# A change to a kernel

A Trainium2 kernel in raw Bass. Each change is traced through the code before it is run; then its result is given, and at the end why.

## The inputs

From the reference program:

~~~python
kernel_name = 'mk_vit_tower_postln_d1_tok_img768_r4_59afe6'
~~~

The reference program's inputs, by name, type and shape:

~~~text
x: float32 [4, 3, 128, 128]
L0_tok_W: float32 [256, 192]
L0_tok_b: float32 [192]
L0_attn_ln_w: float32 [192]
L0_attn_ln_b: float32 [192]
L0_attn_in_proj_w: float32 [768, 192]
L0_attn_conv_w: float32 [384, 1, 4]
L0_attn_conv_b: float32 [384]
L0_attn_x_proj_w: float32 [140, 384]
L0_attn_dt_proj_w: float32 [384, 12]
L0_attn_dt_proj_b: float32 [384]
L0_attn_A_log: float32 [384, 64]
L0_attn_D: float32 [384]
L0_attn_out_proj_w: float32 [192, 384]
L0_ffn_router_w: float32 [64, 192]
L0_ffn_w_gate: float32 [64, 192, 64]
L0_ffn_w_up: float32 [64, 192, 64]
L0_ffn_w_down: float32 [64, 64, 192]
~~~

## The kernel

This version passes the check below. Parts that the changes do not touch are left out, as marked.

~~~python
from contextlib import ExitStack
import concourse.bass as bass
from concourse import mybir
F32 = mybir.dt.float32
BF16 = mybir.dt.bfloat16
I32 = mybir.dt.int32
ALU = mybir.AluOpType
ACT = mybir.ActivationFunctionType
NB = 4
T = 192
TT = 96
E = 192
EK = 96
NC = 3
N = 64
R = 12
CONV = 4
PAIRS = 32
# ... lines 19 to 21 left out
GROUPS = N // G4
STEPS = NC * GROUPS
SLOTS = 2 * STEPS
W = G4 * T
TA = 128
TB = T - TA
# ... lines 28 to 44 stand in the diff
    cheb = np.polynomial.Chebyshev.fit(at, np.log1p(at) / at, DEG, domain=[0, 1])
    return [float(c) for c in cheb.convert(kind=np.polynomial.Polynomial).coef]
def where(s):
# ... lines 48 to 54 stand in the diff
        return each * (2 * c + e + 1)
    return each * (2 * NC + 2 * (G - 1) + e + 1)
# ... lines 57 to 67 left out
        self.engine, self.sem, self.n = engine, sem, 0
# ... lines 69 to 74 left out
def vit_mamba_moe(nc, x, tok_w, tok_b, ln_w, ln_b, in_w, conv_w, conv_b, xp_w, dtp_w, dtp_b, a_log, d_skip, out_w,
                  router_w, wgu, wd, ident, out):
    with ExitStack() as ctx:
# ... lines 78 to 91 left out
        dtw = sb("dtw", [R, NC * 128])
# ... lines 93 to 114 left out
        dtr = sb("dtr", [R, T])
# ... lines 116 to 125 left out
        res = sb("res", [TT, 2, E])
# ... lines 127 to 137 left out
        ores = sb("ores", [TT, 2, E])
# ... lines 139 to 155 left out
        pYa, pYb, pM, pF = bank("pYa"), bank("pYb"), bank("pM"), bank("pF")
# ... lines 157 to 182 left out
        def front_bank(b, spare):
            return spare if b == 0 else pF
# ... lines 185 to 190 left out
        def turns(b):
            return [(0,), (1,), (2,)] if b == 0 else [(0, 1), (2,)]
# ... lines 193 to 198 left out
        def _(sp):
# ... lines 200 to 203 left out
            def load_c(G):
                b, g = G // GROUPS, G % GROUPS
                sp.wait_ge(s["c_out"], 16 * (b + 1))
                if G >= CB:
                    sp.wait_ge(s["hc_done"], NC * (G - CB + 1))
                src = c_dram[b % 2, g * G4:(g + 1) * G4, :].rearrange("(o r) t -> o (r t)", o=1).to_broadcast([128, W])
                sp.dma_start(cb[:, G % CB, :], src).then_inc(s[f"c_loaded{G % CB}"], 16)
            def load_gu(kk):
                if kk >= ER:
                    sp.wait_ge(s["gu_done"], kk - ER + 1)
                sp.dma_start(gu_w[:, kk % ER].rearrange("p k g c -> p (k g c)"),
                             wgu[:, kk % PAIRS, :]).then_inc(s[f"gu_loaded{kk % ER}"], 16)
            def load_dn(kk):
                if kk >= ER:
                    sp.wait_ge(s["dn_done"], kk - ER + 1)
                sp.dma_start(dn_w[:, kk % ER, :], wd[:, kk % PAIRS, :]).then_inc(s[f"dn_loaded{kk % ER}"], 16)
            def load_rw(b, g):
                if b * 8 + g >= 2:
                    sp.wait_ge(s["hm_ready"], b * PAIRS + 4 * (g - 2) + 4)
                for e2 in range(2):
                    at = e2 * 32 + g * 4
                    src = rw_dram[b % 2, at:at + 4, :].rearrange("(o r) t -> o (r t)", o=1).to_broadcast([64, 4 * T])
                    sp.dma_start(rwb[e2 * 64:e2 * 64 + 64, g % 2].rearrange("p r t -> p (r t)"),
                                 src).then_inc(s[f"rwb_loaded{g % 2}"], 16)
# ... lines 228 to 247 stand in the diff
                kk = mb * PAIRS + k
                if k % 4 == 0 and 4 <= k < 28:
                    load_rw(mb, k // 4 + 1)
                if kk + ER < NB * PAIRS:
                    load_gu(kk + ER)
                if kk + ER - 1 < NB * PAIRS:
                    load_dn(kk + ER - 1)
            load_x(0)
            load_weights(sp, True)
            for kk in range(ER):
                load_gu(kk)
            for kk in range(ER - 1):
                load_dn(kk)
            store_c(0)
            for G in range(C_LEAD):
                load_c(G)
            for b in range(NB):
# ... lines 265 to 267 left out
                if b > 0:
                    beside.append(Background(tail(b - 1)))
                if b + 1 < NB:
                    beside.append(Background(front(b + 1)))
                for st in range(STEPS):
# ... lines 273 to 280 stand in the diff
                        w.upto(2 * st + 1)
                for w in beside:
                    w.rest()
            Background(tail(NB - 1)).rest()
            Background(store(NB - 2)).rest()
            for k in range(PAIRS):
                experts(NB - 1, k)
            Background(store(NB - 1)).rest()
            sp.wait_ge(s["stored"], 16 * NB)
        @block.tensor
# ... lines 291 to 297 stand in the diff
                    pe.wait_ge(s["uT_copied"], 3 * b)
                if b > 1:
                    pe.wait_ge(s["rwT_ready"], b - 1)
                for t in range(2):
                    for k in range(2):
# ... lines 303 to 309 stand in the diff
                    for t in range(2):
# ... lines 311 to 330 stand in the diff
                    pe.wait_ge(s["xs_ready"], xs_count(b))
                for c in range(NC):
                    if b == 0:
# ... lines 334 to 339 stand in the diff
                for c in range(NC):
                    pe.matmul(o[:, 448:512], xs[:, p, c, TA:], xpw[:, c, R:R + N], start=(c == 0), stop=(c == 2))
                for c in range(NC):
# ... lines 343 to 367 stand in the diff
                    pe.wait_ge(s["uT_copied"], 3 * b + 2)
                for c in cs:
                    o, at = turned_bank(b, c), (c - cs[0]) * 256
                    for r in range(2):
                        mm = pe.matmul(o[:, at + r * 128:at + r * 128 + 128], u[:, c, r * TA:r * TA + 128], idn[:, 0:128],
                                       start=True, stop=True, is_transpose=True)
                mm.then_inc(s["uT_done"], len(cs))
            def in_proj(o, g):
                for m in range(2):
                    for k in range(2):
                        mm = pe.matmul(o[:, m * T:(m + 1) * T], inw[:, k, (g * 2 + m) * 128:(g * 2 + m + 1) * 128],
                                       hnT[:, k, :], start=(k == 0), stop=(k == 1))
                mm.then_inc(s["in_done"], 1)
            def out_proj(b, chunks):
                for c in chunks:
                    pe.wait_ge(s["y_taken"], 3 * b + c + 1)
                    for t in range(2):
                        mm = pe.matmul(pF[0:TT, t * E:(t + 1) * E], yg[:, c, t * TT:(t + 1) * TT], outw[:, c, :],
# ... lines 386 to 420 stand in the diff
                pe.wait_ge(s["dT_act"], spread_before(G, c, e, 3))
                if at >= XS:
                    pe.wait_ge(s["scan_done"], at - XS + 1)
                o, ch = pX[at % XS], slice(c * 128, (c + 1) * 128)
# ... lines 425 to 429 left out
            def add_y(v, e):
                b, (g, c) = v // STEPS, where(v % STEPS)
                if e == 0:
                    pe.wait_ge(s["hc_done"], v + 1)
                    if b == 0 and g == 0 and c == 0:
                        pe.wait_ge(s["bt_ready"], 3)
                        pe.wait_ge(s["uT_copied"], 2)
                    if g == 0 and b > 0:
                        pe.wait_ge(s["yT_copied"], 3 * (b - 1) + (3 if c == 2 else 2))
                first, last = (g == 0 and e == 0 and c != 1), (g == GROUPS - 1 and e == 1)
                for a in range(2):
                    pe.matmul(y_sum[c][:, 0:128], hc[:, v % HC, e, 0:TA, a], idn[:, 0:128], start=(first and a == 0),
                              stop=(last and a == 1), is_transpose=True, skip_group_check=True)
                mm = pe.matmul(y_sum[c][:, 128:256], hc[:, v % HC, e, TA:T, :].rearrange("p t a -> p (t a)"), idn[:, 0:128],
                               start=False, stop=last, is_transpose=True, skip_group_check=True)
                if e == 1:
                    mm.then_inc(s["y_added"], 1)
            def back_y(b, cs):
                pe.wait_ge(s["yT_copied"], 3 * b + cs[-1] + 1)
                if b == 0:
                    pe.wait_ge(s["skip_ready"], 3)
                if b == NB - 1:
                    pe.wait_ge(s["scan_done"], 2 * NB * STEPS)
                    pe.wait_ge(s["hm2_done"], (NB - 1) * PAIRS)
                elif cs[0] == 2:
                    pe.wait_ge(s["y_taken"], 3 * b + 2)
                else:
                    pe.wait_ge(s["uT_copied"], 3 * (b + 2))
                for c in cs:
                    o = back_tile(b, c)
                    pe.matmul(o, dskip[:, c, :], xs[:, b % 2, c, 0:T], start=True, stop=False, skip_group_check=True)
                    pe.matmul(o[:, TA:T], yT[:, c, 128:256], idn[:, 128:128 + TB], start=False, stop=True,
                              skip_group_check=True)
                    mm = pe.matmul(o[:, 0:TA], yT[:, c, 0:128], idn[:, 0:128], start=False, stop=True,
                                   is_transpose=True, skip_group_check=True)
                mm.then_inc(s["y_back"], len(cs))
            def gate_up(mb, k, g):
                kk = mb * PAIRS + k
                o = gate_bank(mb, k)
                if g == 0:
                    pe.wait_ge(s["h1T_ready"], mb + 1)
                    pe.wait_ge(s[f"gu_loaded{kk % ER}"], 16 * (kk // ER + 1))
                    if mb == NB - 1 and k < ALONE:
                        pe.wait_ge(s["hm2_done"], mb * PAIRS)
                    elif mb == NB - 1:
                        pe.wait_ge(s["hm2_done"], kk - ALONE + 1)
                    elif kk >= GS:
                        pe.wait_ge(s["hm2_done"], kk - GS + 1)
                for c in range(2):
                    mm = pe.matmul(o[:, g * 256:g * 256 + T], gu_w[:, kk % ER, c, g, :], h1T[:, mb % 2, c, :],
                                   start=(c == 0), stop=(c == 1))
                if g == 1:
                    mm.then_inc(s["gu_done"], 1)
            def down(mb, k):
                kk = mb * PAIRS + k
                pe.wait_ge(s[f"dn_loaded{kk % ER}"], 16 * (kk // ER + 1))
                pe.wait_ge(s["hm_ready"], kk + 1)
                if k == 0 and mb > 0:
                    pe.wait_ge(s["sum_taken"], mb)
                for t in range(2):
                    mm = pe.matmul(pM[0:TT, t * E:(t + 1) * E], hm[:, kk % MR, t * TT:(t + 1) * TT], dn_w[:, kk % ER, :],
                                   start=(k == 0 and t == 0), stop=(k == PAIRS - 1), skip_group_check=True)
                mm.then_inc(s["dn_done"], 1)
            Background(front(0)).rest()
            turn_u(0, (0,))
            spread(0, 0)
            spread(0, 1)
            turn_u(0, (1,))
            for b in range(NB):
                beside = []
                if b > 0:
                    beside.append(Background(tail(b - 1)))
                if b + 1 < NB:
# ... lines 503 to 543 stand in the diff
                down(NB - 1, k)
                if k + ALONE < PAIRS:
                    gate_up(NB - 1, k + ALONE, 0)
                    gate_up(NB - 1, k + ALONE, 1)
        @block.scalar
        def _(act):
            def normalised(kind, dst, src, ready):
                for t in range(2):
                    act.activation(dst[:, t, :], src[:, t, :], ACT.Identity, bias=nmr[kind][:, t:t + 1],
# ... lines 553 to 564 stand in the diff
                    act.wait_ge(s["in_done"], 3 * b)
                o = front_bank(b, pG[0])
                for k in range(2):
                    act.activation(hnT[:, k, :], o[0:EK, k * T:(k + 1) * T], ACT.Identity, bias=lnb[:, k:k + 1],
                                   scale=lnw[:, k:k + 1]).then_inc(s["hnT_ready"], 1)
# ... lines 570 to 589 stand in the diff
                    o = front_bank(b, pYa)[:, 0:T] if c == 0 else pF[:, (c - 1) * T:c * T]
                    act.activation(vabs[:, c, :], o, ACT.Abs, bias=dtb[:, c:c + 1]).then_inc(s["vabs_ready"], 1)
                    act.activation(vmax[:, c, :], o, ACT.Relu, bias=dtb[:, c:c + 1]).then_inc(s["vmax_ready"], 1)
                    act.wait_ge(s["vabs_ready"], 3 * b + c + 1)
# ... lines 594 to 600 stand in the diff
                    yield SLOTS + 20
                    z_tanh_0(b)
                    z_tanh_12(b)
            def copy_bc(b):
                o = front_bank(b, pYb)
# ... lines 606 to 609 left out
                act.activation(bt[:, b % 2, 0:N], o[:, 384:448], ACT.Copy, scale=0.5).then_inc(s["bt_ready"], 1)
                for r in range(2):
                    rows = slice(r * 64, r * 64 + 64)
                    act.activation(bt[rows, b % 2, N:], o[rows, 448:512].rearrange("p (j a) -> p j a", a=2)[:, :, r],
                                   ACT.Copy, scale=0.5).then_inc(s["bt_ready"], 1)
            def copy_uT(b, cs):
                act.wait_ge(s["uT_done"], 3 * b + cs[-1] + 1)
                o, n = turned_bank(b, cs[0]), len(cs)
                act.activation(uT[:, b % 2, :, cs[0] * 128:(cs[-1] + 1) * 128].rearrange("p a (c d) -> p c a d", c=n),
                               o[:, 0:n * 256].rearrange("p (c a d) -> p c a d", c=n, a=2),
                               ACT.Copy).then_inc(s["uT_copied"], n)
            def z_tanh_0(b):
# ... lines 622 to 624 left out
                act.activation(zth[:, 0, :], front_bank(b, pG[0])[:, T:2 * T], ACT.Tanh, scale=0.5).then_inc(s["z_tanh"], 1)
            def z_tanh_12(b):
                act.wait_ge(s["in_done"], 3 * b + 3)
                act.activation(zth[:, 1:3, :], pair(front_bank(b, pM)), ACT.Tanh, scale=0.5).then_inc(s["z_tanh"], 1)
            def conv_tanh(b):
                if b > 0:
                    act.wait_ge(s["xs_ready"], xs_count(b - 1))
                for c0, c1 in xs_groups(b):
                    act.wait_ge(s["conv_ready"], 3 * b + c1)
# ... lines 634 to 660 stand in the diff
                normalised("finish", outb, ores, "out_ready")
            def decay(v):
                b, (g, c) = v // STEPS, where(v % STEPS)
                if g == 0:
                    act.wait_ge(s["u_ready"], 3 * b + c + 1)
# ... lines 666 to 671 left out
            def scale_u(G, e, ch):
                b, g = G // GROUPS, G % GROUPS
                act.wait_ge(s["uT_copied"], 3 * b + ch.stop // 128)
                act.wait_ge(s["bt_ready"], 3 * b + 3)
# ... lines 676 to 684 left out
            def copy_yT(b, cs):
                act.wait_ge(s["y_added"], b * STEPS + (GROUPS - 1) * NC + cs[-1] + 1)
                if b > 0:
                    act.wait_ge(s["y_back"], 3 * (b - 1) + cs[-1] + 1)
                o = pYa[:, :] if cs == (0, 1) else pYb[:, 0:256]
                act.activation(yT[:, cs[0]:cs[-1] + 1, :], o.rearrange("p (c d) -> p c d", c=len(cs)),
                               ACT.Copy).then_inc(s["yT_copied"], len(cs))
            def gate_tanh(mb, k):
                kk = mb * PAIRS + k
                act.wait_ge(s["gu_done"], kk + 1)
                if kk >= MR:
                    act.wait_ge(s["hm1_done"], kk - MR + 1)
                act.activation(gth[:, kk % MR, :], gate_bank(mb, k)[:, 0:T], ACT.Tanh, scale=0.5).then_inc(s["g_tanh"], 1)
# ... lines 698 to 711 left out
            first.upto(SLOTS)
# ... lines 713 to 719 left out
            for b in range(NB):
                beside = []
                if b > 1:
                    beside.append(Background(finish(b - 2)))
                if b > 0:
                    beside.append(Background(tail(b - 1)))
                if b + 1 < NB:
                    beside.append(Background(front(b + 1)))
                for st in range(STEPS):
                    v = b * STEPS + st
                    G, c = v // NC, v % NC
                    if v == 0:
# ... lines 732 to 747 stand in the diff
                        first.upto(SLOTS + 2 * st + 1)
                for w in beside:
                    w.rest()
            copy_yT(NB - 1, (0, 1))
            copy_yT(NB - 1, (2,))
            Background(tail(NB - 1)).rest()
            Background(finish(NB - 2)).rest()
            for k in range(PAIRS):
                gate_tanh(NB - 1, k)
            Background(finish(NB - 1)).rest()
        @block.vector
        def _(dve):
            f = Order(dve, s["front_v"])
            w = Order(dve, s["tail_v"])
            fin = Order(dve, s["finish_v"])
            def settle():
                dve.sem_inc(s["settled"], 1)
            def norm(kind, src, st, at):
                st.wait()
                for t in range(2):
                    st.done(dve.bn_stats(stats[kind][:, t, :], src[:, t, :]))
                yield at
                st.wait()
                settle()
                for t in range(2):
# ... lines 773 to 789 stand in the diff
                    dve.wait_ge(s["conv_tanh"], xs_count(b - 1))
# ... lines 791 to 811 stand in the diff
                    dve.wait_ge(s["conv_tanh"], n + 1 if b == 0 else xs_count(b))
                    for to, at in ((slice(0, T), slice(0, T)), (slice(T, T + TB), slice(TA, T))):
# ... lines 814 to 821 stand in the diff
                    if b > 0 and c == 0:
# ... lines 823 to 825 left out
                    for n, k in enumerate(range(DEG - 1, -1, -1)):
                        yield at + paced * (n // 3)
                        f.wait()
                        f.done(dve.scalar_tensor_tensor(poly, poly, LOG1P_Q[k], vexp[:, c, :], ALU.add, ALU.mult))
                    yield at + 3 * paced
                    f.wait()
                    dve.wait_ge(s["vmax_ready"], 3 * b + c + 1)
                    if c == 0:
                        dve.wait_ge(s["xs_ready"], xs_count(b))
                        if b > 1:
                            dve.wait_ge(s["da_ready"], 4 * STEPS * (b - 1))
                    f.done(dve.tensor_tensor(dt[:, p, c, :], poly, vmax[:, c, :], ALU.add))
                    yield at + 3 * paced
# ... lines 839 to 844 left out
                    ins.then_inc(s["u_ready"], 1)
# ... lines 846 to 868 left out
            def gate_12(b):
                dve.wait_ge(s["z_tanh"], 2 * b + 2)
                for c in (1, 2):
                    dve.scalar_tensor_tensor(gate[:, b % 2, c, :], zth[:, c, :], 1.0,
                                             front_bank(b, pM)[:, (c - 1) * T:c * T], ALU.add,
                                             ALU.mult).then_inc(s["gate_ready"], 1)
            def scan(v, e):
                at = slice(e * 2 * T, (e + 1) * 2 * T)
# ... lines 877 to 882 left out
            def gate_product(mb, k):
                kk = mb * PAIRS + k
                o = gate_bank(mb, k)
                dve.wait_ge(s["g_tanh"], kk + 1)
                dve.scalar_tensor_tensor(hm1[:, kk % MR, :], gth[:, kk % MR, :], 1.0, o[:, 0:T], ALU.add,
                                         ALU.mult).then_inc(s["hm1_done"], 1)
                dve.wait_ge(s["hm1_done"], kk + 1)
                if kk >= MR:
                    dve.wait_ge(s["hm_ready"], kk - MR + 1)
                dve.tensor_tensor(hm2[:, kk % MR, :], hm1[:, kk % MR, :], o[:, 256:256 + T],
                                  ALU.mult).then_inc(s["hm2_done"], 1)
            def take_y(b, c):
                dve.wait_ge(s["y_back"], 3 * b + c + 1)
                dve.wait_ge(s["gate_ready"], 3 * b + c + 1)
                if b > 0:
                    dve.wait_ge(s["op_done"], b)
                dve.scalar_tensor_tensor(yg[:, c, :], back_tile(b, c), 0.5, gate[:, b % 2, c, :], ALU.mult,
                                         ALU.mult).then_inc(s["y_taken"], 1)
            def tail(b):
                yield 16
                dve.wait_ge(s["op_done"], b + 1)
                if b > 0:
# ... lines 905 to 912 stand in the diff
                dve.wait_ge(s["logit_ready"], b + 1)
                settle()
                for t in range(2):
# ... lines 916 to 929 stand in the diff
                    w.done(dve.scalar_tensor_tensor(lmask[:, t, :], lmask[:, t, :], 1.0, lexp[:, t, :], ALU.mult, ALU.mult,
# ... lines 931 to 934 left out
                for t in range(2):
# ... lines 936 to 950 stand in the diff
            for b in range(NB):
                beside = []
                if b > 1:
                    beside.append(Background(finish(b - 2)))
                if b > 0:
                    beside.append(Background(tail(b - 1)))
                if b + 1 < NB:
                    beside.append(Background(front(b + 1)))
                for st in range(STEPS):
                    v = b * STEPS + st
                    scan(v, 0)
# ... lines 962 to 971 stand in the diff
                    if b == 0:
                        first.upto(SLOTS + 2 * st + 1)
# ... lines 974 to 977 left out
            Background(tail(NB - 1)).rest()
            Background(finish(NB - 2)).rest()
            for k in range(PAIRS):
                gate_product(NB - 1, k)
            Background(finish(NB - 1)).rest()
        @block.gpsimd
        def _(pool):
            def contract(v):
                G = v // NC
                if v % NC == 0:
                    pool.wait_ge(s[f"c_loaded{G % CB}"], 16 * (G // CB + 1))
# ... lines 989 to 991 left out
                pool.tensor_tensor(hc[:, v % HC].rearrange("p e t a -> p e a t"),
                                   hs[:, v % HS].rearrange("p (e a t) -> p e a t", e=2, a=2),
                                   cb[:, G % CB].rearrange("p (e a t) -> p e a t", e=2, a=2),
                                   ALU.mult).then_inc(s["hc_done"], 1)
            def weigh(mb, k):
                kk = mb * PAIRS + k
                g = k // 4
                if k % 4 == 0:
                    pool.wait_ge(s[f"rwb_loaded{g % 2}"], 32 * (mb * 4 + g // 2 + 1))
                pool.wait_ge(s["hm2_done"], kk + 1)
                if kk >= MR:
                    pool.wait_ge(s["dn_done"], kk - MR + 1)
                pool.tensor_tensor(hm[:, kk % MR, :], hm2[:, kk % MR, :], rwb[:, g % 2, k % 4, :],
                                   ALU.mult).then_inc(s["hm_ready"], 1)
            def norm(kind, b, st):
                v, r, m, nm = var[kind], rstd[kind], mv[kind], nmean[kind]
                if b == 0:
                    pool.wait_ge(s["power_set"], 1)
                pool.wait_ge(s[kind + "_mv"], 2 * b + 2)
                if b > 0:
                    pool.wait_ge(s[{"front": "hn_ready", "tail": "h1_ready", "finish": "out_ready"}[kind]], 2 * b)
                st.done(pool.tensor_scalar(v[:, :], m[:, :, 1], EPS, 1.0, ALU.add, ALU.mult))
                st.done(pool.tensor_scalar(nm[:, :], m[:, :, 0], -1.0, 0.0, ALU.mult, ALU.add))
                st.wait()
                st.done(pool.tensor_tensor(r[:, :], v[:, :], minus_half[:, :], ALU.pow))
# ... lines 1017 to 1029 stand in the diff
            fin = Order(pool, s["finish_p"])
            pool.memset(minus_half[:, :], -0.5).then_inc(s["power_set"], 1)
            Background(front(0)).rest()
            for b in range(NB):
                beside = []
                if b > 1:
                    beside.append(Background(finish(b - 2)))
                if b > 0:
                    beside.append(Background(tail(b - 1)))
                if b + 1 < NB:
                    beside.append(Background(front(b + 1)))
                for st in range(STEPS):
                    v = b * STEPS + st
# ... lines 1043 to 1050 stand in the diff
                    x.rest()
            Background(tail(NB - 1)).rest()
            Background(finish(NB - 2)).rest()
            for k in range(PAIRS):
                weigh(NB - 1, k)
            Background(finish(NB - 1)).rest()
LOG1P_Q = log1p_coefficients()
def kernel(**inputs):
    import numpy as np
    import concourse.bacc as bacc
    from concourse import mybir as mb
    from concourse.bass_utils import run_bass_kernel_spmd as run
# ... lines 1063 to 1068 left out
    gu = np.stack([gate, up]).reshape(2, 2, PAIRS, 2, EK, 64)
# ... lines 1070 to 1096 left out
~~~

## The check

Each version is built for the chip and then run in the instruction-level simulator with its race detector on. The run must end, and the outputs must be finite and agree with the reference within bounds. A version can fail by a data race, a semaphore race, a deadlock, NaN or inf, wrong values, a read of memory that it has not written, or a refusal by the build. The simulator fills memory that was never written with NaN and refuses most reads of bytes that still belong to an earlier tile.

## Change 1, to the kernel above

~~~diff
--- before.py
+++ after.py
@@ -28,17 +28,18 @@
 XS = 2
 DA = 3
 DT = 2
-CB = 7
-C_LEAD = 5
+CB = 6
+C_LEAD = 4
 HS = 4
 HC = 6
 Y_LAG = 2
 MR = 6
-ER = 6
+ER = 8
 GS = 2
 ALONE = 6
-MOE_FIRST = 16
-MOE_STEPS = (42, 42, 32)
+EARLY = 3
+MOE_FIRST = 19
+MOE_STEPS = (44, 44, 29)
 def log1p_coefficients():
     import numpy as np
     at = 0.5 + 0.5 * np.cos(np.pi * (np.arange(DEG + 1) + 0.5) / (DEG + 1))
@@ -48,7 +49,8 @@
     return s // NC, s % NC
 def moe_step(mb, k):
     return (mb + 1) * STEPS + MOE_FIRST + k * MOE_STEPS[mb] // PAIRS
-MOE_AT = {moe_step(mb, k): (mb, k) for mb in range(NB - 1) for k in range(PAIRS)}
+MOE_AT = {v: [(mb, k) for mb in range(NB - 1) for k in range(PAIRS) if moe_step(mb, k) == v]
+          for v in range(NB * STEPS)}
 LAST_DOWN = {moe_step(mb, PAIRS - 1) + 1: mb for mb in range(NB - 1)}
 def spread_before(G, c, e, each):
     if G == 0:
@@ -228,20 +230,20 @@
             def front(b):
                 yield 10
                 load_x(b)
-                yield 60
+                yield 67
                 store_c(b)
             def store_c(b):
                 sp.wait_ge(s["c_copied"], b + 1)
                 sp.dma_start(c_dram[b % 2], cT[:, :]).then_inc(s["c_out"], 16)
             def tail(b):
-                yield 29
+                yield 33
                 sp.wait_ge(s["rwT_ready"], b + 1)
                 sp.dma_start(rw_dram[b % 2], rwT[:, :]).then_inc(s["rw_out"], 16)
                 sp.wait_ge(s["rw_out"], 16 * (b + 1))
                 for g in range(2):
                     load_rw(b, g)
             def store(b):
-                yield 28
+                yield 40
                 sp.wait_ge(s["out_ready"], 2 * b + 2)
                 sp.dma_start(out_v[:, b], outb[:, :, :]).then_inc(s["stored"], 16)
             def experts(mb, k):
@@ -273,8 +275,8 @@
                     g, c = where(st)
                     for w in beside:
                         w.upto(2 * st)
-                    if b * STEPS + st in MOE_AT:
-                        experts(*MOE_AT[b * STEPS + st])
+                    for mb, k in MOE_AT[b * STEPS + st]:
+                        experts(mb, k)
                     if c == 0 and b * GROUPS + g + C_LEAD < NB * GROUPS:
                         load_c(b * GROUPS + g + C_LEAD)
                     for w in beside:
@@ -291,7 +293,7 @@
         def _(pe):
             def front(b):
                 p = b % 2
-                yield 32
+                yield 34
                 weights_wait(pe, b, "w_embed")
                 pe.wait_ge(s["x_in"], 16 * (b + 1))
                 if b > 0:
@@ -303,7 +305,7 @@
                         mm = pe.matmul(pF[0:TT, t * E:(t + 1) * E], xb[:, k, t * TT:(t + 1) * TT], tokw[:, k, :],
                                        start=(k == 0), stop=(k == 1))
                 mm.then_inc(s["embed_done"], 1)
-                yield 39
+                yield 42
                 pe.wait_ge(s["hn_ready"], 2 * b + 2)
                 o = front_bank(b, pG[0])
                 for k in range(2):
@@ -311,20 +313,20 @@
                         mm = pe.transpose(o[0:EK, k * T + t * TT:k * T + (t + 1) * TT], hn[:, t, k * EK:(k + 1) * EK],
                                           idn[0:TT, 0:TT])
                 mm.then_inc(s["hnT_done"], 1)
-                yield 41
+                yield 45
                 weights_wait(pe, b, "w_in_proj")
                 pe.wait_ge(s["hnT_ready"], 2 * b + 2)
                 in_proj(pF, 0)
-                yield 46
+                yield 51
                 if b > 0:
                     pe.wait_ge(s["conv_ready"], 3 * b + 2)
                 in_proj(front_bank(b, pG[0]), 1)
-                yield 51
+                yield 57
                 if b > 0:
                     pe.wait_ge(s["conv_ready"], 3 * b + 3)
                     pe.wait_ge(s["gate_ready"], 3 * b + 1)
                 in_proj(front_bank(b, pM), 2)
-                yield 56
+                yield 62
                 weights_wait(pe, b, "w_x_proj")
                 if b > 0:
                     pe.wait_ge(s["gate_ready"], 3 * b + 3)
@@ -334,6 +336,9 @@
                         pe.wait_ge(s["xs_ready"], c + 1)
                     mm = pe.matmul(pF[0:R, 0:T], xpw[:, c, 0:R], xs[:, p, c, 0:T], start=(c == 0), stop=(c == 2))
                 mm.then_inc(s["xp_done"], 1)
+                if b == 0:
+                    dt_proj(b, (0,))
+                    dt_proj(b, (1, 2))
                 o = front_bank(b, pYb)
                 for c in range(NC):
                     pe.matmul(o[:, 384:448], xs[:, p, c, 0:TA], xpw[:, c, R:R + N], start=(c == 0), stop=(c == 2))
@@ -343,25 +348,26 @@
                     mm = pe.matmul(o[0:N, T:2 * T], xpw[:, c, R + N:R + 2 * N], xs[:, p, c, 0:T], start=(c == 0),
                                    stop=(c == 2))
                 mm.then_inc(s["xp_done"], 1)
-                yield 58
+                if b > 0:
+                    yield 66
+                    pe.wait_ge(s["bt_ready"], 3 * b + 3)
+                    dt_proj(b, (0,))
+                    yield 69
+                    dt_proj(b, (1, 2))
+                if b > 0:
+                    for n, cs in enumerate(turns(b)):
+                        yield 84 + 2 * n
+                        turn_u(b, cs)
+            def dt_proj(b, cs):
                 pe.wait_ge(s["dtr_ready"], b + 1)
-                if b > 0:
-                    pe.wait_ge(s["bt_ready"], 3 * b + 3)
-                pe.matmul(front_bank(b, pYa)[:, 0:T], dtw[:, 0:128], dtr[:, :], start=True,
-                          stop=True).then_inc(s["dtp_done"], 1)
-                yield 60
-                if b > 0:
+                if b > 0 and cs[0] > 0:
                     pe.wait_ge(s["vmax_ready"], 3 * b + 1)
-                for c in (1, 2):
-                    mm = pe.matmul(pF[:, (c - 1) * T:c * T], dtw[:, c * 128:(c + 1) * 128], dtr[:, :], start=True,
-                                   stop=True)
+                for c in cs:
+                    o = front_bank(b, pYa)[:, 0:T] if c == 0 else pF[:, (c - 1) * T:c * T]
+                    mm = pe.matmul(o, dtw[:, c * 128:(c + 1) * 128], dtr[:, :], start=True, stop=True)
                 mm.then_inc(s["dtp_done"], 1)
-                if b > 0:
-                    for n, cs in enumerate(turns(b)):
-                        yield 79 + 4 * n
-                        turn_u(b, cs)
             def turn_u(b, cs):
-                pe.wait_ge(s["u_ready"], 3 * b + cs[-1] + 1)
+                pe.wait_ge(s["u_ready"], 3 * b + (cs[-1] + 1 if b == 0 else NC))
                 pe.wait_ge(s["vmax_ready"], 3 * b + 3)
                 pe.wait_ge(s["bt_ready"], 3 * b + 3)
                 if cs[0] == 2:
@@ -386,35 +392,38 @@
                                        start=(c == 0 and t == 0), stop=(c == 2), skip_group_check=True)
                 return mm
             def tail(b):
-                yield 12
+                yield 14
                 weights_wait(pe, b, "w_tail")
                 if b + 1 < NB:
                     pe.wait_ge(s["uT_copied"], 3 * (b + 2))
-                else:
-                    pe.wait_ge(s["rwT_ready"], b)
-                out_proj(b, (0, 1, 2)).then_inc(s["op_done"], 1)
-                yield 21
+                out_proj(b, (0, 1, 2) if b + 1 < NB else (2,)).then_inc(s["op_done"], 1)
+                yield 22
                 pe.wait_ge(s["h1_ready"], 2 * b + 2)
                 for k in range(2):
                     for t in range(2):
                         mm = pe.transpose(pF[0:EK, k * T + t * TT:k * T + (t + 1) * TT],
                                           h1[:, b % 2, t, k * EK:(k + 1) * EK], idn[0:TT, 0:TT])
                 mm.then_inc(s["h1T_done"], 1)
-                yield 22
+                yield 24
                 pe.wait_ge(s["h1T_ready"], b + 1)
                 for t in range(2):
                     for k in range(2):
                         mm = pe.matmul(pF[0:TT, t * 64:(t + 1) * 64], h1T[:, b % 2, k, t * TT:(t + 1) * TT],
                                        rw_w[:, k, :], start=(k == 0), stop=(k == 1))
                 mm.then_inc(s["rt_done"], 1)
-                yield 27
+                if b == NB - 1:
+                    for k in range(EARLY):
+                        gate_up(b, k, 0)
+                        gate_up(b, k, 1)
+                yield 31
                 pe.wait_ge(s["wrep_ready"], 2 * b + 2)
                 for t in range(2):
                     mm = pe.transpose(pF[0:64, t * TT:(t + 1) * TT], wrep[:, t, :], idn[0:TT, 0:TT])
                 mm.then_inc(s["wT_done"], 1)
                 yield 2 * MOE_FIRST - 2
-                gate_up(b, 0, 0)
-                gate_up(b, 0, 1)
+                if b + 1 < NB:
+                    gate_up(b, 0, 0)
+                    gate_up(b, 0, 1)
             def spread(v, e):
                 G, c = v // NC, v % NC
                 at, slot = 2 * v + e, G % DT
@@ -503,41 +512,50 @@
                     beside.append(Background(front(b + 1)))
                 for st in range(STEPS):
                     v = b * STEPS + st
-                    mb, k = MOE_AT.get(v, (0, PAIRS))
+                    pairs = MOE_AT[v]
+                    ahead = [(mb, k + 1) for mb, k in pairs if k + 1 < PAIRS]
                     if v + 1 < NB * STEPS:
                         spread(v + 1, 0)
                     if v >= Y_LAG:
                         add_y(v - Y_LAG, 0)
                     for w in beside:
                         w.upto(2 * st)
-                    if k + 1 < PAIRS:
-                        gate_up(mb, k + 1, 0)
+                    for mb, k in ahead[:1]:
+                        gate_up(mb, k, 0)
                     if v + 1 < NB * STEPS:
                         spread(v + 1, 1)
-                    if k + 1 < PAIRS:
-                        gate_up(mb, k + 1, 1)
+                    for mb, k in ahead[:1]:
+                        gate_up(mb, k, 1)
                     if v >= Y_LAG:
                         add_y(v - Y_LAG, 1)
                     if v in LAST_DOWN:
                         down(LAST_DOWN[v], PAIRS - 1)
-                    if 0 < k < PAIRS:
-                        down(mb, k - 1)
-                    if b > 0 and st in (2, 4):
-                        back_y(b - 1, (0, 1) if st == 2 else (2,))
+                    for mb, k in pairs:
+                        if k > 0:
+                            down(mb, k - 1)
+                    for mb, k in ahead[1:]:
+                        gate_up(mb, k, 0)
+                        gate_up(mb, k, 1)
+                    if b > 0 and st in (3, 5):
+                        back_y(b - 1, (0, 1) if st == 3 else (2,))
                     if v == 0:
                         turn_u(0, (2,))
                     for w in beside:
                         w.upto(2 * st + 1)
                 for w in beside:
                     w.rest()
-            for v in range(NB * STEPS - Y_LAG, NB * STEPS):
-                add_y(v, 0)
-                add_y(v, 1)
+            add_y(NB * STEPS - 2, 0)
+            add_y(NB * STEPS - 2, 1)
             down(NB - 2, PAIRS - 1)
-            for c in range(NC):
+            for c in range(2):
                 back_y(NB - 1, (c,))
+            add_y(NB * STEPS - 1, 0)
+            add_y(NB * STEPS - 1, 1)
+            pe.wait_ge(s["rwT_ready"], NB - 1)
+            out_proj(NB - 1, (0, 1))
+            back_y(NB - 1, (2,))
             Background(tail(NB - 1)).rest()
-            for k in range(1, ALONE):
+            for k in range(EARLY, ALONE):
                 gate_up(NB - 1, k, 0)
                 gate_up(NB - 1, k, 1)
             for k in range(PAIRS):
@@ -553,12 +571,12 @@
                                    scale=rstd[kind][:, t:t + 1]).then_inc(s[ready], 1)
             def front(b):
                 p = b % 2
-                yield 38
+                yield 42
                 act.wait_ge(s["front_rstd"], b + 1)
                 if b > 0:
                     act.wait_ge(s["hnT_done"], b)
                 normalised("front", hn, h[:, p], "hn_ready")
-                yield 40
+                yield 45
                 weights_wait(act, b, "w_in_proj")
                 act.wait_ge(s["hnT_done"], b + 1)
                 if b > 0:
@@ -570,20 +588,20 @@
                 if b == 0:
                     conv_tanh(b)
                 else:
-                    yield 47
+                    yield 55
                     z_tanh_0(b)
-                    yield 52
+                    yield 59
+                    conv_tanh(b)
+                    yield 62
                     z_tanh_12(b)
-                    yield 53
-                    conv_tanh(b)
-                yield 57
+                yield 66
                 act.wait_ge(s["xp_done"], 2 * b + (1 if b == 0 else 2))
                 act.activation(dtr[:, :], pF[0:R, 0:T], ACT.Copy, scale=0.5).then_inc(s["dtr_ready"], 1)
                 if b > 0:
                     copy_bc(b)
                 weights_wait(act, b, "w_x_proj")
                 for c in range(NC):
-                    yield 59 + 2 * c
+                    yield (68, 71, 71)[c]
                     act.wait_ge(s["dtp_done"], 2 * b + (1 if c == 0 else 2))
                     if b > 0:
                         act.wait_ge(s["u_ready"], 3 * b)
@@ -594,7 +612,7 @@
                     act.activation(vexp[:, c, :], vabs[:, c, :], ACT.Exp, scale=-1.0).then_inc(s["vexp_ready"], 1)
                 if b > 0:
                     for n, cs in enumerate(turns(b)):
-                        yield 81 + 4 * n
+                        yield 87 + 2 * n
                         copy_uT(b, cs)
                 if b == 0:
                     copy_bc(b)
@@ -634,27 +652,27 @@
                     act.activation(cth[:, c0:c1, :], cacc[:, c0:c1, :], ACT.Tanh, scale=0.5).then_inc(s["conv_tanh"], 1)
             def tail(b):
                 p = b % 2
-                yield 20
+                yield 21
                 act.wait_ge(s["tail_rstd"], b + 1)
                 if b > 1:
                     act.wait_ge(s["sum_taken"], b - 1)
                 normalised("tail", h1[:, p], res, "h1_ready")
-                yield 22
+                yield 25
                 act.wait_ge(s["h1T_done"], b + 1)
                 if b > 1:
                     act.wait_ge(s["gu_done"], (b - 1) * PAIRS)
                 act.activation(h1T[:, p], pair(pF[0:EK, :]), ACT.Copy).then_inc(s["h1T_ready"], 1)
-                yield 25
+                yield 29
                 act.wait_ge(s["nmax_ready"], b + 1)
                 for t in range(2):
                     act.activation(lexp[:, t, :], logit[:, t, :], ACT.Exp, bias=nmax[:, t:t + 1]).then_inc(s["lexp_ready"], 1)
-                yield 28
+                yield 34
                 act.wait_ge(s["wT_done"], b + 1)
                 if b > 0:
                     act.wait_ge(s["rw_out"], 16 * b)
                 act.activation(rwT[:, :], pF[0:64, 0:T], ACT.Copy).then_inc(s["rwT_ready"], 1)
             def finish(b):
-                yield 27
+                yield 38
                 act.wait_ge(s["finish_rstd"], b + 1)
                 if b > 0:
                     act.wait_ge(s["stored"], 16 * b)
@@ -732,16 +750,16 @@
                         copy_uT(0, (2,))
                         for e in range(2):
                             scale_u(0, e, slice(256, 384))
-                    if v in MOE_AT:
-                        gate_tanh(*MOE_AT[v])
                     if v + 2 < NB * STEPS:
                         decay(v + 2)
+                    for mb, k in MOE_AT[v]:
+                        gate_tanh(mb, k)
                     for w in beside:
                         w.upto(2 * st)
                     if c < 2 and G + 1 < NB * GROUPS:
                         scale_u(G + 1, c, slice(0, NC * 128))
-                    if b > 0 and st in (1, 2):
-                        copy_yT(b - 1, (0, 1) if st == 1 else (2,))
+                    if b > 0 and st in (2, 3):
+                        copy_yT(b - 1, (0, 1) if st == 2 else (2,))
                     for w in beside:
                         w.upto(2 * st + 1)
                     if b == 0:
@@ -773,17 +791,17 @@
                     dve.bn_aggr(mv[kind][:, t, :], stats[kind][:, t, :]).then_inc(s[kind + "_mv"], 1)
             def front(b):
                 p = b % 2
-                yield 33
+                yield 36
                 weights_wait(dve, b, "w_embed")
                 dve.wait_ge(s["embed_done"], b + 1)
                 dve.tensor_tensor(h[:, p], pair(pF[0:TT, :]), tokb[:, :, :].to_broadcast([TT, 2, E]),
                                   ALU.add).then_inc(s["h_ready"], 1)
-                yield 34
+                yield 37
                 dve.wait_ge(s["h_ready"], b + 1)
                 if b > 0:
                     dve.wait_ge(s["hn_ready"], 2 * b)
-                yield from norm("front", h[:, p], f, 35)
-                yield 42
+                yield from norm("front", h[:, p], f, 37)
+                yield 47
                 weights_wait(dve, b, "w_in_proj")
                 dve.wait_ge(s["in_done"], 3 * b + 1)
                 if b > 0:
@@ -791,21 +809,19 @@
                 for k in range(CONV):
                     for c in range(2):
                         conv(b, c, k, pF[:, c * T:(c + 1) * T])
-                    yield 43 + k
-                yield 48
+                    yield 47 + k
+                yield 53
                 dve.wait_ge(s["in_done"], 3 * b + 2)
                 if b > 0:
                     dve.wait_ge(s["z_tanh"], 2 * b + 1)
                 for k in range(CONV):
                     conv(b, 2, k, front_bank(b, pG[0])[:, 0:T])
                     if k == 1:
-                        yield 49
-                yield 50
+                        yield 54
+                yield 55
                 if b > 0:
                     gate_0(b)
-                    yield 53
-                    gate_12(b)
-                yield 55
+                yield 60
                 if b > 0:
                     dve.wait_ge(s["y_taken"], 3 * (b - 1))
                 for n, (c0, c1) in enumerate(xs_groups(b)):
@@ -814,8 +830,11 @@
                         ins = dve.scalar_tensor_tensor(xs[:, p, c0:c1, to], cth[:, c0:c1, at], 1.0, cacc[:, c0:c1, at],
                                                        ALU.add, ALU.mult)
                     ins.then_inc(s["xs_ready"], 1)
+                if b > 0:
+                    yield 63
+                    gate_12(b)
                 for c in range(NC):
-                    at = (65, 65, SLOTS + 1)[c] if b == 0 else 65 + 4 * c
+                    at = (70, 70, SLOTS + 1)[c] if b == 0 else 73 + 4 * c
                     paced = int(b > 0)
                     poly = (pG[1] if b == 0 else pF)[:, 0:T]
                     yield at
@@ -905,8 +924,8 @@
                     dve.wait_ge(s["h1_ready"], 2 * b)
                 w.done(dve.scalar_tensor_tensor(res[:, :, :], h[:, b % 2], 2.0, pair(pF[0:TT, :]), ALU.mult, ALU.add))
                 yield 17
-                yield from norm("tail", res, w, 18)
-                yield 24
+                yield from norm("tail", res, w, 17)
+                yield 26
                 dve.wait_ge(s["rt_done"], b + 1)
                 dve.tensor_copy(logit[:, :, :], pF[0:TT, 0:128].rearrange("p (t e) -> p t e", t=2)
                                 ).then_inc(s["logit_ready"], 1)
@@ -916,14 +935,14 @@
                     w.done(dve.max(top8[:, t, :], logit[:, t, :]))
                 w.wait()
                 dve.tensor_scalar(nmax[:, :], top8[:, :, 0], -1.0, None, ALU.mult).then_inc(s["nmax_ready"], 1)
-                yield 25
+                yield 27
                 for t in range(2):
                     w.done(dve.match_replace(lrest[:, t, :], top8[:, t, :], logit[:, t, :], -3.0e38))
                 w.wait()
                 lmask = pF[0:TT, 128:256].rearrange("p (t e) -> p t e", t=2)
                 w.done(dve.tensor_tensor(lmask, lrest[:, :, :], pF[0:TT, 0:128].rearrange("p (t e) -> p t e", t=2),
                                          ALU.not_equal))
-                yield 26
+                yield 29
                 w.wait()
                 dve.wait_ge(s["lexp_ready"], 2 * b + 2)
                 for t in range(2):
@@ -936,15 +955,15 @@
                     dve.tensor_scalar(wrep[:, t, :], lmask[:, t, :], winv[:, t:t + 1], 0.5, ALU.mult,
                                       ALU.mult).then_inc(s["wrep_ready"], 1)
             def finish(b):
-                yield 22
+                yield 31
                 dve.wait_ge(s["dn_done"], (b + 1) * PAIRS)
                 dve.wait_ge(s["h1_ready"], 2 * b + 2)
                 if b > 0:
                     dve.wait_ge(s["out_ready"], 2 * b)
                 dve.tensor_tensor(ores[:, :, :], h1[:, b % 2], pair(pM[0:TT, :]), ALU.add).then_inc(s["sum_taken"], 1)
-                yield 23
+                yield 32
                 dve.wait_ge(s["sum_taken"], b + 1)
-                yield from norm("finish", ores, fin, 24)
+                yield from norm("finish", ores, fin, 32)
             dve.memset(da[:, :, :].rearrange("p s (a t) -> p (s a) t", a=G4)[:, :, 0:1], 0.0).then_inc(s["da_reset"], 1)
             first = Background(front(0))
             first.upto(SLOTS - 1)
@@ -962,10 +981,10 @@
                     for x in beside:
                         x.upto(2 * st)
                     scan(v, 1)
-                    if v in MOE_AT:
-                        gate_product(*MOE_AT[v])
-                    if b > 0 and st in (4, 5):
-                        for c in (0, 1) if st == 4 else (2,):
+                    for mb, k in MOE_AT[v]:
+                        gate_product(mb, k)
+                    if b > 0 and st in (5, 6):
+                        for c in (0, 1) if st == 5 else (2,):
                             take_y(b - 1, c)
                     for x in beside:
                         x.upto(2 * st + 1)
@@ -1017,13 +1036,13 @@
                 st.wait()
                 pool.tensor_tensor(nmr[kind][:, :], nm[:, :], r[:, :], ALU.mult).then_inc(s[kind + "_rstd"], 1)
             def front(b):
-                yield 36
+                yield 38
                 norm("front", b, f)
             def tail(b):
                 yield 18
                 norm("tail", b, w)
             def finish(b):
-                yield 24
+                yield 34
                 norm("finish", b, fin)
             f = Order(pool, s["front_p"])
             w = Order(pool, s["tail_p"])
@@ -1043,8 +1062,8 @@
                     for x in beside:
                         x.upto(2 * st)
                     contract(v)
-                    if v in MOE_AT:
-                        weigh(*MOE_AT[v])
+                    for mb, k in MOE_AT[v]:
+                        weigh(mb, k)
                     for x in beside:
                         x.upto(2 * st + 1)
                 for x in beside:
~~~

### Trace

1. Hunks in order.
- Constants: `CB` 7→6, `C_LEAD` 5→4, `ER` 6→8, `EARLY = 3`, `MOE_FIRST = 19`, `MOE_STEPS = (44, 44, 29)`. They touch rings `cb`, `gu_w`, `dn_w` and their semaphores.
- `MOE_AT` becomes lists of pairs.
- SP: positions of `store_c`, `tail`, `store`; list loop over `experts`.
- PE: front and tail positions, new `dt_proj`, `turn_u` waits for all `u_ready` when b>0, last-block `out_proj` split, early `gate_up`, `back_y` at st 3 and 5, new epilogue.
- ACT: positions, `conv_tanh` before `z_tanh_12`, `decay` before `gate_tanh`, `copy_yT` at st 2 and 3.
- DVE: positions, `gate_12` after `xs`, `take_y` at st 5 and 6.
- Pool: positions, list loop over `weigh`.

2. Schedule of pairs. GROUPS = N // G4; `bt` and `W` fit G4 = 4, so STEPS = 48. mb 0: k=0 at v=67, k=31 at 67+42=109. mb 1: 115 to 157. mb 2: 163 to 163+28=191, the last step. LAST_DOWN is 110, 158 and 192; 192 is never reached, and `down(NB - 2, PAIRS - 1)` follows the loop. All 32 pairs per mb are issued. Only mb 2 has doubles (29 steps for 32 pairs): k=0,1, then 10,11, then 21,22.

3. Does a double deadlock? At v=163, pairs are (2,0),(2,1) and ahead is (2,1),(2,2). ACT's `gate_tanh(2,1)` needs gu_done 66, from PE in the same step. PE needs `spread(164, 1)` first, hence scan(163,1); DVE issues that before its gate products. `decay(v + 2)` is already ahead of `gate_tanh`. Next `down(2,0)` needs hm_ready 65, given by Pool after `contract(v)` and hm2_done 65. `gate_up(2,2)` needs hm2_done ≥ 66-2+1 = 65, so bank reuse waits for pair 0. Middle double 10,11: down(9), down(10), then gate_up(12) with hm2_done through pair 10. No cycle, and block 3 has no `front` to interleave.

4. Rings. `load_c(G)` for G = current+4 waits for hc_done of group current-2; nothing circular. Across a block, group +16 is requested at st 36, while `store_c` sits at 67 (st 33). `c_dram[b % 2]` reuse: by st 33 SP has waited for hc_done of group 9 of the current block, past all readers of the older block. `load_gu(kk + 8)` waits gu_done kk+1; `load_dn(kk + 7)` waits dn_done kk, met by the same step's down. At most one load per slot semaphore is in flight. Space: two more expert slots against one less `cb` slot is small growth; the total lies in left-out lines.

5. Positions that now cross between engines. PE 24 waits `h1T_ready` from ACT 25. PE stops in st 12 before `spread(13,1)`; ACT in st 12 needs decay(14) (scan 11), a gate_tanh whose gate_up was issued in an earlier step, and h1T_done from PE 22. No cycle.

6. DVE 53 waits `z_tanh` ≥ 2b+1, now at ACT 55. DVE stops in st 26's second half with scan(26,0) and scan(26,1) issued. ACT st 27 needs decay(29), whose slot held 26; gate_tanh from a gate_up at st ≤ 26; `scale_u(10,0)`, whose slot held group 8, last spread at PE st 25; and in_done 3b+2 from PE 51. PE can stall at `spread(28,0)` on scan_done 55, but ACT 55 needs nothing after that. A stall, not a deadlock.

7. PE 62 waits gate_ready 3b+3, from DVE 63. PE stops in st 31 after `spread(32,0)`. DVE needs scan(31,*), spread at PE st 30; the pair product, with its gate_up already issued (mb 0 and 1 have no doubles); and z_tanh 2b+2 from ACT 62, which needs in_done from PE 57. Closed by `wait_ge(in_done, 3 * b + 3)` being met at st 28.

8. PE 86, `turn_u(b, (2,))`, waits uT_copied 3b+2 from ACT 87. ACT st 43 needs decay(45) after scan 42, a gate_tanh already fed, `scale_u`, and uT_done from PE 84. Fine. `decay` of the next block starts at st 46, after DVE 84. SP 33 waits for ACT 34, which needs no new SP load.

9. `dt_proj`. b=0: xp_done 1, ACT copies `dtr`, PE writes `pYa` then pF; `dtr_ready` covers the pF read. The second xp_done comes later, and ACT reads it only in `copy_bc`, after the vabs loop. b>0: `bt_ready` and `dtr_ready` guard pF, `vmax_ready` 3b+1 guards chunks 1 and 2. dtp_done counts stay 2 per block.

10. `gate_12` after xs: it reads pF. PE overwrites pF only after gate_ready 3b+3, so that is ordered. `conv_tanh` reads `cacc` only.

11. y hand-over. PE st 2 `add_y` of c=0 waits for yT_copied from ACT st 2, which needs y_added through c=1 of the previous block, at PE st 0. For c=2: PE st 4 against ACT st 3. `back_y` (2,) at PE st 5 waits y_taken from DVE st 5. Does `out_proj` at 14, waiting only y_taken 3b+1 for c=0, hit take_y(2)'s tile? `spread(8,0)` in st 7 waits scan_done 15, i.e. scan(7,0), queued behind take_y(2) of st 6 on DVE; the Trainium skill (TensorE page) says DVE is strict FIFO. Ordered.

12. Epilogue. `add_y(190)` brings y_added to 191, enough for `copy_yT(3, (0, 1))`, so back_y 0 and 1 can run before add_y(191), which writes y_sum[2] in pYb. hm2_done 96 is issued inside the loop. `out_proj(3,(0,1))` writes pF after rwT_ready 3. Could `back_tile(3, c)` be pF or pYb? It is left out; beside `yT_copied`, its waits name only scans and hm2, and the earlier code ran back_y(0) before waiting for rwT or the third yT copy, which points away from both. `op_done` comes once, from chunk 2.

13. Early `gate_up` for k<3 precedes the wT transposes. Banks: the earlier code issued k=0..5 after wT with no wait for ACT's pF read, so pF is not among them. The other banks are free: y_taken 12 was waited in `out_proj`, yT_copied in `back_y`, and hm2_done 96 in `gate_up`. h1T_ready 4 precedes. The loop restarts at EARLY, so each k is issued once.

14. Finish. The last down for mb 0 and 1 is at st 14, DVE takes the sum at 31, and the first down of the next mb is past st 19 with `sum_taken`. `store` at 40 follows ACT 38.

15. Weighing: no fault was found. The riskiest new points are DVE 53 waiting on ACT 55, closed by scan(26,1) being issued first, and the epilogue's pF write before back_y(2), resting on `pe.wait_ge(s["rwT_ready"], NB - 1)` and an unseen tile map. The forecast is a pass.

Verdict before the run: it passes the check (chance of passing: 83 in 100).

### Result

The version passed the check. It also gave the right result on a Trainium2 chip.

## Why change 1 passed

A near version failed with a data race:

~~~text
PsumBankConflict: PSUM bank conflict (core 0): PE WRITE(pF) and the earlier DVE WRITE(pF) both use PSUM bank 7, partitions 0-31, and nothing orders them: the earlier instruction is DVE instruction #193 and engine PE is only synchronized with DVE instructions through #192.
Prior Instruction I-8885 : DVE TensorScalarPtr wait:S[vexp_ready]>=6 out=[dt.float32@pF_set:[[512, 128], [1, 192]]] in=[dt.float32@vexp_set+384:[[576, 128], [1, 192]], 0.005126102142457865] op0=AluOpType.mult reverse0=False op1=AluOpType.bypass reverse1=False apply_transpose=False is_tensor_scalar_addr=False is_scalar_tensor_tensor=False is_tensor_tensor_scan=False negate_second_output=False  update:S[front_v]++1
[cut]
~~~

From that version to this one:

~~~diff
--- before.py
+++ after.py
@@ -357,5 +357,5 @@
                 if b > 0:
                     for n, cs in enumerate(turns(b)):
-                        yield 82 + 4 * n
+                        yield 84 + 2 * n
                         turn_u(b, cs)
             def dt_proj(b, cs):
@@ -368,5 +368,5 @@
                 mm.then_inc(s["dtp_done"], 1)
             def turn_u(b, cs):
-                pe.wait_ge(s["u_ready"], 3 * b + cs[-1] + 1)
+                pe.wait_ge(s["u_ready"], 3 * b + (cs[-1] + 1 if b == 0 else NC))
                 pe.wait_ge(s["vmax_ready"], 3 * b + 3)
                 pe.wait_ge(s["bt_ready"], 3 * b + 3)
@@ -613,5 +613,5 @@
                 if b > 0:
                     for n, cs in enumerate(turns(b)):
-                        yield 85 + 4 * n
+                        yield 87 + 2 * n
                         copy_uT(b, cs)
                 if b == 0:
@@ -835,5 +835,5 @@
                     gate_12(b)
                 for c in range(NC):
-                    at = (70, 70, SLOTS + 1)[c] if b == 0 else 74 + 4 * c
+                    at = (70, 70, SLOTS + 1)[c] if b == 0 else 73 + 4 * c
                     paced = int(b > 0)
                     poly = (pG[1] if b == 0 else pF)[:, 0:T]
~~~

The most fragile place is `turn_u(b, (0, 1))` for b > 0. It writes the bank from `turned_bank`, whose body is not printed, while DVE keeps `poly` of chunk 2 in `pF`. The message names `pF` and `S[vexp_ready]>=6`: block 1, chunk 2.

In the near version PE waited only for `3 * b + cs[-1] + 1` = 5, the u of chunk 1. At position 82 PE has also passed `spread(42, 0)` (steps counted in the block), so it is ordered behind scan(41,0). DVE starts chunk 2 at 74 + 8 = 82, after scan(41,0) and before scan(41,1). Nothing ordered that write: DVE #193 against "through #192".

The kernel before the change had the same weak wait. There chunk 2 ended at position 76, and PE at 79 had passed `spread(40, 1)`, so scan(39,1) covered it.

Here chunk 2 runs from 81 to 84 and PE turns at 84, ordered only behind scan(42,0). That would leave the last add, which reads `poly` at 84, uncovered (not run). `(cs[-1] + 1 if b == 0 else NC)` makes PE wait for u of chunk 2, after that add. It cannot deadlock: DVE reaches 84 with `spread(42, 0)` already issued. The rule is the message's and the PSUM page's: two engines on one bank and quadrant must be ordered.

The trace in hindsight. The forecast was right. One detail is false: step 14 puts the first down of the next mb past st 19, but `down(2, 0)` is issued in st 19 itself (v = 163, as step 3 says). It does no harm, because `down` waits for `sum_taken` and DVE takes the sum at 31, in st 15. The forecast was reached without the decisive check, though: step 1 lists the new `u_ready` wait, and step 8 traces only `uT_copied` for chunk 2 at position 86. No step sets the `turn_u` write against DVE's `poly` in `pF`, and step 15 names two other places as riskiest. The numbers for doubles, rings, scans and y hand-over recount correctly. Steps 12 and 13 rested on unprinted bank maps (`back_tile`, `gate_bank`) and inferred them from the earlier order, and step 4 left the space total open; the passing build, simulation and chip run settle those doubts for this version.

To carry over. When a schedule change moves a PE write and another engine's use of one PSUM bank closer together, work out which scan or semaphore count orders PE behind the last access to that bank; a wait on an earlier chunk may have been enough only because of the old spacing.
